# A change to a kernel

A Trainium2 kernel in raw Bass. Each change is traced through the code before it is run; then its result is given, and at the end why.

## The inputs

From the reference program:

~~~python
kernel_name = 'mk_decoder_postln_d1_seqx_r8_5a9664'
~~~

The reference program's inputs, by name, type and shape:

~~~text
x: float32 [64, 64, 128]
ctx_1024: float32 [64, 64, 128]
L0_attn_mask: bool [4, 256]
L0_attn_W_qk: float32 [128, 1024]
L0_attn_W_v: float32 [128, 128]
L0_attn_W_out: float32 [128, 128]
L0_attn_b_out: float32 [128]
L0_attn_conv: float32 [8, 21]
L0_xattn_w_igate: float32 [4, 384]
L0_xattn_b_igate: float32 [4]
L0_xattn_w_fgate: float32 [4, 384]
L0_xattn_b_fgate: float32 [4]
L0_xattn_ln_weight: float32 [128]
L0_ffn_shared_up: float32 [1, 128, 512]
L0_ffn_shared_down: float32 [1, 512, 128]
L0_ffn_routed_up: float32 [8, 128, 512]
L0_ffn_routed_down: float32 [8, 512, 128]
L0_ffn_router_w: float32 [128, 8]
~~~

## The kernel

This version passes the check below. Parts that the changes do not touch are left out, as marked.

~~~python
import concourse.bass as bass
from concourse import mybir
from contextlib import ExitStack
F32 = mybir.dt.float32
F32R = mybir.dt.float32r
BF16 = mybir.dt.bfloat16
I32 = mybir.dt.int32
ALU = mybir.AluOpType
ACT = mybir.ActivationFunctionType
AX = mybir.AxisListType
P = 128
B, S, D = 64, 64, 128
NT = B * S // P
GT = 4
NG = NT // GT
# ... lines 16 to 19 left out
NH, DH = 4, 32
FF, E = 512, 8
FC = FF // P
# ... lines 23 to 29 stand in the diff
DUMP = 9
REG = B * S + P
NR = NG // 2
RT = 2 * GT
BIG = 1e30
LN_EPS = 1e-5
N_CONST, N_TABLES, N_MASK = 16, 23, 17
class Steps:
    def __init__(self, eng, sem):
        self.eng, self.sem, self.base, self.n = eng, sem, 0, 0
    def __call__(self, ins):
        self.n += 1
        ins.then_inc(self.sem, 1)
        self.eng.wait_ge(self.sem, self.base + self.n)
    def start(self, base):
        self.base, self.n = base, 0
# ... lines 46 to 48 left out
def spread(ap, shape):
    return ap.unsqueeze(len(shape) - 1).broadcast_to(shape)
def decoder_layer(nc, x, ctx_in, w_qk, w_v, w_out, b_out, conv, w_ig, b_ig, w_fg, b_fg, ln_w,
                  sh_up, sh_down, ro_up, ro_down, router_w, out):
    es = ExitStack()
    def sb(name, shape, dt=F32):
        return es.enter_context(nc.sbuf_tensor(name, shape, dt))
# ... lines 56 to 58 left out
    bank = [pair[:, n, :] for n in range(2)]
# ... lines 60 to 64 left out
    slots = nc.dram_tensor("slots", (E * REG + FILL_TILES * P, ROW), F32, kind="Internal").ap()
    routed = nc.dram_tensor("routed", (2 * B * S + DUMP * P, D), F32, kind="Internal").ap()
    tkr = sb("tkr", [P, NT, ROW])
    tok = tkr[:, :, 0:D]
    x2T = sb("x2T", [P, NT * P])
# ... lines 70 to 74 left out
    onesb = sb("onesb", [P, P], BF16)
    trib = sb("trib", [P, P], BF16)
# ... lines 77 to 89 left out
    HR = P // GT
    wg = [sb(f"wg{n}", [P, 2, HR]) for n in range(2)]
# ... lines 92 to 97 left out
    zbuf = sb("zbuf", [P, max(H * W, NT * ROW)])
    z = [a[:, 0:H * W].rearrange("p (h w) -> p h w", h=H) for a in (zbuf, wup)]
    tk1 = zbuf[:, 0:NT * ROW].rearrange("p (t r) -> p t r", r=ROW)
# ... lines 101 to 126 left out
    arow = sb("arow", [P, P])
# ... lines 128 to 132 left out
    al = [sb(f"al{n}", [P, GT, 2, S]) for n in range(2)]
# ... lines 134 to 151 left out
    mvf = sb("mvf", [P, NT, 2])
    lnf = sb("lnf", [P, NT])
    rstdf = sb("rstdf", [P, NT])
    shift = sb("shift", [P, NT])
    lg = sb("lg", [P, RT, E])
    m8 = sb("m8", [P, RT])
    cand = sb("cand", [P, RT, E])
    hot = sb("hot", [P, 2, RT, E])
    hotb = sb("hotb", [P, RT, E], BF16)
    psum_e = sb("psum_e", [P, RT])
    p2nd = sb("p2nd", [P, RT])
    io_e = sb("io_e", [P, E])
    io_128 = sb("io_128", [1, NT])
# ... lines 165 to 175 stand in the diff
    cnt = sb("cnt", [1, E])
    padi = sb("padi", [1, E], I32)
    gt = sb("gt", [1, E, NT])
# ... lines 179 to 185 stand in the diff
    tau0 = sb("tau0", [1, LATE])
    tcmp = sb("tcmp", [1, LATE, E])
    texp = sb("texp", [1, LATE])
# ... lines 189 to 203 left out
    const_p const_v wq_ok read_ok gwT_ps gw_ok vsteps xT_ps xT_ok xhi_ok xlo_ok
    wqlo_ok z_ps z_ok s_ps v_ps v_ok logit_ok exp_ok pT_ps pT_ok av_ps o_ok oT_ps oT_ok pr_ps
    res_ok stat_ok mv_ok lnv_ok rstd_ok x1_ok asteps cs_ok x1T_ps x1T_ok cT_ps cT_ok g_ps
# ... lines 207 to 213 stand in the diff
    ld_xr = [sem(f"ld_xr{n}") for n in range(NX)]
    sc_y = [sem(f"sc_y{n}") for n in range(4)]
    ld_y = [sem(f"ld_y{n}") for n in range(NG)]
    scat = [sem(f"scat{n}") for n in range(NR)]
# ... lines 218 to 222 left out
    D_TILES = [(1, g + 1) for g in range(NG - 3)] + [(0, NG - 3), (4, NG - 2), (0, NG - 2)]
    def total(t):
        g, k = t // GT, t % GT
# ... lines 226 to 233 stand in the diff
    @block.sync
    def _(sp):
        def load_x(g):
            r = slice(g * GT, g * GT + GT)
# ... lines 238 to 258 left out
        for n in range(FILL_TILES // DUMP):
            rows = slice(E * REG + n * DUMP * P, E * REG + (n + 1) * DUMP * P)
# ... lines 261 to 269 left out
        def second_copy(g):
            r = slice(g * GT, g * GT + GT)
            sp.wait_ge(s["x2_ok"], GT * g + GT)
            if g > 0:
                sp.wait_ge(s["tk_ok"], 16 * g)
            sp.dma_start(tk1[:, r, 0:D], tok[:, r, :]).then_inc(s["tk_ok"], 16)
        for g in range(5):
            context(g)
        sp.wait_ge(s["iota_ok"], 1)
# ... lines 279 to 283 left out
        def load_slots(t, n):
            row = sp.value_load(toffi[0:1, bass.ds(t, 1)], min_val=0, max_val=E * REG + (SLOT_TILES - 1) * P)
# ... lines 286 to 291 left out
        sp.wait_ge(s["toff_ok"], 1)
        for b in range(NR // 2):
            sp.wait_ge(scat[b], 16 * 2 * RT)
        for n in range(NX):
            load_slots(n, n)
        sp.wait_ge(s["cnt_ok"], 1)
        for e in range(E):
            row = sp.value_load(padi[0:1, e:e + 1], min_val=0, max_val=E * REG - P)
            sp.dma_start(slots[bass.ds(row, P), :], slots[E * REG + e * P:E * REG + e * P + P, :]).then_inc(s["st_pad"], 16)
        slot_loop(1, EARLY // NX)
        sp.wait_ge(s["toff_ok"], 2)
        sp.wait_ge(s["st_pad"], 16 * E)
        for b in range(NR // 2, NR):
            sp.wait_ge(scat[b], 16 * 2 * RT)
# ... lines 306 to 311 left out
        for g in range(NG):
            r = slice(g * GT, g * GT + GT)
            if g >= 2:
                sp.wait_ge(ld_y[max(g - 3, 0)], 32)
            for k, y in enumerate((y0, y1)):
                sp.dma_start(y[:, r, :], routed[k * B * S:(k + 1) * B * S, :].rearrange("(p t) d -> p t d", t=NT)[:, r, :])\
                    .then_inc(ld_y[g], 16)
        for g in range(NG):
            r = slice(g * GT, g * GT + GT)
# ... lines 321 to 325 left out
    def _(pool):
        st = Steps(pool, s["const_p"])
# ... lines 328 to 333 left out
        def bias_in(g):
            r = g4(g * GT) if not isinstance(g, int) else slice(g * GT, g * GT + GT)
            pool.wait_ge(s["ld_attn"], 16 * 3)
            pool.wait_ge(s["xT_ps"], g + 1)
            pool.tensor_tensor(tok[:, r, :], tok[:, r, :], bout[:, :].unsqueeze(1).broadcast_to([P, GT, D]), ALU.add)\
                .then_inc(s["tokb_ok"], 1)
        st(pool.memset(ident[:, :], 0.0))
        st(pool.affine_select(out=ident[:, :], in_=ident[:, :], compare_op=ALU.not_equal, fill=1.0,
                              base=0, pattern=[[-1, P]], channel_multiplier=1))
        st(pool.memset(flip[:, :], 0.0))
        st(pool.affine_select(out=flip[:, :].rearrange("p (a s) -> p a s", a=2), in_=flip[:, :].rearrange("p (a s) -> p a s", a=2),
                              compare_op=ALU.not_equal, fill=1.0, base=1 - S, pattern=[[0, 2], [1, S]], channel_multiplier=1))
        st(pool.memset(trib[:, :], 1.0))
        st(pool.affine_select(out=trib[:, :], in_=trib[:, :], compare_op=ALU.is_gt, fill=0.0, base=0,
                              pattern=[[1, P]], channel_multiplier=-1))
        st(pool.memset(cen[:, :], -1.0 / DH))
        for h in range(NH):
            v = cen[:, h * DH:(h + 1) * DH]
            st(pool.affine_select(out=v, in_=v, compare_op=ALU.is_ge, fill=0.0, base=-h * DH, pattern=[[0, DH]], channel_multiplier=1))
            st(pool.affine_select(out=v, in_=v, compare_op=ALU.is_ge, fill=0.0, base=(h + 1) * DH - 1, pattern=[[0, DH]], channel_multiplier=-1))
        st(pool.tensor_tensor(cen[:, :], cen[:, :], ident[:, :], ALU.add))
        st(pool.iota(io_e[:, :], [[-1, E]], base=E, channel_multiplier=0, allow_small_or_imprecise_dtypes=True))
        st(pool.iota(io_128[:, :], [[P, NT]], base=0, channel_multiplier=0, allow_small_or_imprecise_dtypes=True))
# ... lines 357 to 363 stand in the diff
        bias_in(1)
        st(pool.memset(prefill[:, :, :], 0.0))
        pool.iota(prefill[:, :, :].bitcast(I32)[:, :, DEST], [[P, DUMP]], base=2 * B * S,
                  channel_multiplier=1).then_inc(s["pre_ok"], 1)
# ... lines 368 to 370 left out
        key = ident[:, :].rearrange("p (i r) -> p i r", i=GT)[:, :, HR // 2:HR]
        tiles = [P, 2 * GT, GT, HR // 2]
        for q in range(2):
            mst(pool.tensor_copy(al[q][:, :, :, :].rearrange("p k a (i r) -> p (k a) i r", i=GT),
                                 key.unsqueeze(1).broadcast_to(tiles)))
        for a in range(2):
            mst(pool.tensor_scalar(drop_s[:, a, :].rearrange("p (i r) -> p i r", i=GT), key, BIG, None, ALU.mult))
        mst(pool.tensor_scalar(drop_s[:, :, 0], drop_s[:, :, 0], -BIG, None, ALU.add))
        pool.wait_ge(s["gw_ok"], 1)
        mst(pool.tensor_scalar(emul[:, :], onlymask[:, :], -1.0, None, ALU.add))
        mst(pool.tensor_scalar(row[:, NH:2 * NH], row[:, NH:2 * NH], onlymask[:, 0:1], None, ALU.add))
        for q in range(2):
            for k in range(GT):
                r = slice(k * HR, k * HR + 2 * NH)
                mst(pool.tensor_scalar(al[q][r, k, :, :], al[q][r, k, :, :], a_add[r, 0:1], None, ALU.add))
        pool.wait_ge(s["ld_small"], 16 * 4)
        mst(pool.tensor_scalar(onlymask[:, :], onlymask[:, :], -2.0 * BIG, None, ALU.mult))
        mst(pool.tensor_tensor(bi[:, :], bi[:, :], onlymask[:, :], ALU.add))
# ... lines 389 to 392 left out
        def weighted(g):
            pool.wait_ge(s["h_ok"], 2 * g + 2)
            if g > 0:
                pool.wait_ge(s["res1_ok"], g)
            pool.tensor_tensor(hlw[:, :, :].rearrange("p (k h) d -> p k (h d)", k=GT),
                               hst[g % 2][:, :, :].rearrange("p (k h) d -> p k (h d)", k=GT),
                               lnw[:, :].unsqueeze(1).broadcast_to([P, GT, D]), ALU.mult).then_inc(s["hlw_ok"], 1)
        def scatter(n):
            t, k = n // 2, n % 2
            g = t // GT
            if n % (2 * GT) == 0:
                pool.wait_ge(s["slot_ok"], g // 2 + 1)
# ... lines 405 to 414 stand in the diff
            scatter(first + 2)
            pool.wait_ge(s["u_ps"], GT * g + 1)
            scatter(first + 3)
            pool.wait_ge(s["dd_ps"], GT * g + 4)
            scatter(first + 4)
            pool.wait_ge(s["u_ps"], GT * g + 2)
            scatter(first + 5)
            pool.wait_ge(s["lg_ps"], g - 1)
            scatter(first + 6)
# ... lines 424 to 430 stand in the diff
            scatter(first + 1)
            pool.wait_ge(s["shk_ps"], 3 * (g - 1) + 2)
            scatter(first + 2)
            pool.wait_ge(s["shd_ps"], g)
            scatter(first + 3)
# ... lines 436 to 446 stand in the diff
        scatter(first + 1)
        pool.wait_ge(s["shu_ps"], FC + FC)
        scatter(first + 2)
        pool.wait_ge(s["shk_ps"], 2)
        scatter(first + 3)
        pool.wait_ge(s["shd_ps"], 1)
        scatter(first + 4)
        pool.wait_ge(s["lg_ps"], NG - 1)
        scatter(first + 5)
# ... lines 456 to 458 left out
        scatter(IN_LOOP - 2)
        pool.wait_ge(s["shd_ps"], NG)
        scatter(IN_LOOP - 1)
        def rows_out(t, n):
            pause(pool, s["y_ok"], t + 1, s["passed_pool"])
            pool.indirect_dma_start(routed, bass.IndirectOffsetOnAxis(ap=xr[n][:, :].bitcast(I32)[:, DEST:DEST + 1], axis=0),
# ... lines 465 to 472 stand in the diff
        for n in range(SLOT_TILES % NX):
            rows_out(SLOT_TILES - SLOT_TILES % NX + n, n)
    @block.scalar
    def _(act):
# ... lines 477 to 501 left out
        def v_evac(g, first):
# ... lines 503 to 505 left out
            for half in range(2):
                r = slice(half * S, half * S + S)
                act.activation(vblk[r, :, half, 0:DV], bank[7][r, :].rearrange("p (n d) -> p n d", d=DV),
# ... lines 509 to 515 left out
        def queries(g, h):
            r = slice(h * DH, (h + 1) * DH)
            act.activation(qblk[g % 2][r, :, h, :], x_bank(g)[r, :].rearrange("p (n s) -> p n s", s=S),
                           ACT.Copy).then_inc(s["qblk_ok"], 1)
        def values(g):
            act.wait_ge(s["vc_ps"], g + 1)
# ... lines 522 to 604 left out
        group_a(0, 0, True, first=True)
# ... lines 606 to 617 left out
        def x2_keep(g):
            act.wait_ge(s["x2T_ps"], g + 1)
            act.activation(x2T[:, g * W:(g + 1) * W], bank[2][:, :], ACT.Copy).then_inc(s["x2e_ok"], 1)
        def probabilities(r):
            act.wait_ge(s["lmax_ok"], r + 1)
            act.activation(lg[:, :, :], lg[:, :, :], ACT.Exp).then_inc(s["lexp_ok"], 1)
# ... lines 624 to 627 left out
        def decays(g, k):
            act.wait_ge(s["dd_ps"], GT * g + k + 1)
# ... lines 630 to 632 left out
        def heads_keep(g):
            act.wait_ge(s["nrm_ok"], g + 1)
            if g >= 2:
                act.wait_ge(s["hlw_ok"], g - 1)
# ... lines 637 to 650 left out
        def group_b(g):
            now, before, last = 0 <= g < NG, 0 <= g - 1 < NG, 0 <= g - 2 < NG
# ... lines 653 to 658 stand in the diff
                decays(g, 0)
            if before:
                squares(g - 1)
            if last:
# ... lines 663 to 665 left out
            if after:
# ... lines 667 to 670 left out
            if before:
# ... lines 672 to 677 left out
            if after:
                queries(g + 1, 2)
                queries(g + 1, 3)
            if last:
# ... lines 682 to 684 left out
            if after:
                maxima(g + 1)
            if second:
                turned_ctx(g + 2)
# ... lines 689 to 695 stand in the diff
        def x2_high(g):
            if g >= 2:
                act.wait_ge(s["shu_ps"], FC * (g - 1))
            act.wait_ge(s["x2e_ok"], g + 1)
# ... lines 700 to 730 left out
        probabilities(NR - 1)
# ... lines 732 to 744 left out
        def last_rstd(g):
            r = slice(g * GT, g * GT + GT)
# ... lines 747 to 750 left out
        def last_act(g):
            act.wait_ge(s["shift_ok"], min(g + 1, NG - 1))
# ... lines 753 to 762 left out
    def _(pe):
        mm = pe.matmul
        def warm(n):
            for _ in range(n):
                mm(bank[4][:, 0:P], ident[:, :], ident[:, :], start=True, stop=True)
        def filler(b, n):
            for _ in range(n):
                mm(bank[b][:, 0:P], ident[:, :], ident[:, :], start=True, stop=True)
# ... lines 771 to 782 left out
        def z_mm(g, h):
# ... lines 784 to 788 left out
            mm(bank[4 + h % 2][:, :], wq_hi[:, h, :], xh[:, :], start=True, stop=False)
            mm(bank[4 + h % 2][:, :], wq_lo[:, h, :], xh[:, :], start=False, stop=False)
            mm(bank[4 + h % 2][:, :], wq_hi[:, h, :], xl[:, :], start=False, stop=True).then_inc(s["z_ps"], 1)
        def proj(g, k):
            pe.wait_ge(s["oT_ok"], GT * g + k + 1)
            mm(bank[2 + k % 2][:, 264:264 + D], oT[:, :], wo[:, :], start=True, stop=True).then_inc(s["pr_ps"], 1)
# ... lines 795 to 837 left out
        def group_a(g):
            more, first, last = g + 1 < NG, g == 0, g == NG - 1
# ... lines 840 to 843 left out
            if last:
                pe.wait_ge(s["const_p"], N_CONST)
# ... lines 846 to 877 left out
            if last:
# ... lines 879 to 882 left out
            if last:
# ... lines 884 to 890 left out
            if last:
# ... lines 892 to 909 left out
        def centred(g):
            for k in range(GT):
                m = mm(c_bank(g)[:, k * P:(k + 1) * P], cT[g % 2][:, k * P:(k + 1) * P], cen[:, :], start=True, stop=True)
            m.then_inc(s["vc_ps"], 1)
        def gates(g):
# ... lines 915 to 918 left out
            for ty in range(2):
                for n, src in enumerate((xTp[g % 2], cT[g % 2])):
                    for k in range(GT):
                        m = mm(bank[7][k * HR:(k + 1) * HR, ty * P:(ty + 1) * P], wg[n][:, ty, :], src[:, k * P:(k + 1) * P],
                               start=(n == 0), stop=(n == 1), skip_group_check=True)
            m.then_inc(s["g_ps"], 1)
        pe.wait_ge(s["const_p"], 2)
# ... lines 926 to 932 left out
        for h in range(H):
# ... lines 934 to 938 left out
            if h == 5:
                pe.wait_ge(s["const_p"], 4)
                pe.wait_ge(s["ld_hank"], 16)
                mm(bank[2][:, :], flip[:, :], hankel.rearrange("p h s -> p (h s)"), start=True, stop=True).then_inc(s["hank_ps"], 1)
# ... lines 943 to 952 left out
        pe.wait_ge(s["read_ok"], NT)
# ... lines 954 to 964 left out
        def qk(g, k):
            q, t = g % 2, GT * g + k
            if t >= 2:
# ... lines 968 to 974 stand in the diff
                mm(bk[a * S:(a + 1) * S, 0:256], cT[q][:, k * P + a * S:k * P + a * S + S],
                   qblk[q][:, 2 * k + a, :, :], start=True, stop=True)
            for a in range(2):
                m = mm(bk[a * S:(a + 1) * S, 256:512], al[q][:, k, a, :], rh[q][:, a, :, :], start=True, stop=True)
            m.then_inc(s["dd_ps"], 1)
        def av(g, k):
            q = g % 2
            if k == 0:
# ... lines 983 to 988 stand in the diff
                    r = slice(a * S, (a + 1) * S)
                    c = (k % 2) * 132 + h * 33
                    m = mm(bank[5 + k // 2][r, c:c + 33], cmat[r, k % 2, h * S:(h + 1) * S],
                           vals[q][r, k, h, :], start=True, stop=True)
            m.then_inc(s["u_ps"], 1)
        def x2_turn(g):
# ... lines 995 to 1002 stand in the diff
        def router(g):
            pe.wait_ge(s["x2e_ok"], g + 1)
            for k in range(GT):
                m = mm(bank[2][:, k * E:(k + 1) * E], x2T[:, g * W + k * P:g * W + (k + 1) * P], rw[:, :], start=True, stop=True)
# ... lines 1007 to 1020 stand in the diff
                    pe.wait_ge(s["sh_ok"], FC * (g - 1) + c + 1)
                if c == 0:
                    pe.wait_ge(s["xlo_ok"], NG + 2 + g)
                u, f = bank[SH_BANK[c]][:, :], slice(c * P, (c + 1) * P)
                mm(u, sup_hi[:, f], x2_hi[g % 2], start=True, stop=False)
                mm(u, sup_lo[:, f], x2_hi[g % 2], start=False, stop=False)
                mm(u, sup_hi[:, f], x2_lo[g % 2], start=False, stop=True).then_inc(s["shu_ps"], 1)
        def group_b(g):
            now, last = 0 <= g < NG, 0 <= g - 2 < NG
            after, second = 0 <= g + 1 < NG, 0 <= g + 2 < NG
            if now:
                floors(g)
                qk(g, 0)
                qk(g, 1)
            if after:
# ... lines 1036 to 1043 stand in the diff
                pe.wait_ge(s["floor_ok"], NG)
                sh_up_mm(0, [2])
            if now:
                qk(g, 2)
                av(g, 0)
            if last:
                x2_turn(g - 2)
            if now:
                qk(g, 3)
            if now:
                av(g, 1)
# ... lines 1055 to 1060 stand in the diff
                pe.wait_ge(s["qblk_ok"], NH * NG)
                sh_up_mm(0, [0])
            if g == NG - 1:
                pe.wait_ge(s["c_ok"], NT - 1)
                sh_up_mm(0, [3])
            if last:
# ... lines 1067 to 1071 left out
        pe.wait_ge(s["res_ok"], NT + GT)
        for g in range(NG):
            group_b(g)
        def sh_down_mm(g):
# ... lines 1076 to 1078 left out
            for k in range(GT):
                for c in range(FC):
                    m = mm(bank[4 + g % 2][:, k * D:(k + 1) * D], shT[g % 2][:, c, k * P:(k + 1) * P], sdn[:, c, :],
                           start=(c == 0), stop=(c == FC - 1))
                m.then_inc(s["shk_ps"] if k < GT - 1 else s["shd_ps"], 1)
        pe.wait_ge(s["c_ok"], NT)
# ... lines 1085 to 1088 left out
        ranks(NR - 2)
# ... lines 1090 to 1099 left out
        ranks(NR - 1)
# ... lines 1101 to 1110 left out
        def up(t, n):
# ... lines 1112 to 1115 left out
            for c in range(FC):
                m = mm(bank[2 + n % 2][:, c * P:(c + 1) * P], wst[:, n % 2, c * P:(c + 1) * P], xrT[:, n % 2, :],
                       start=True, stop=True)
            m.then_inc(s["up_ps"], 1)
        def down(t, n):
# ... lines 1121 to 1124 left out
            for c in range(FC):
                m = mm(bank[6 + n % 2][:, 0:D], hT[:, n % 2, c * P:(c + 1) * P],
# ... lines 1127 to 1135 left out
        def base_in(g):
# ... lines 1137 to 1144 left out
            mm(bank[FIN_BANK[g]][:, :], ident[:, :], tok[:, g * GT:g * GT + GT, :], start=True, stop=False, skip_group_check=True)
        def sums(g):
            r = slice(g * GT, g * GT + GT)
            pe.wait_ge(ld_y[g], 32)
            mm(bank[FIN_BANK[g]][:, :], ident[:, :], y0[:, r, :], start=False, stop=False, skip_group_check=True)
            mm(bank[FIN_BANK[g]][:, :], ident[:, :], y1[:, r, :], start=False, stop=True, skip_group_check=True).then_inc(s["tot_ps"], 1)
        pe.wait_ge(s["sh_ok"], FC * NG)
        sh_down_mm(NG - 1)
        pe.wait_ge(s["toff_ok"], 1)
# ... lines 1154 to 1162 left out
        pe.wait_ge(s["toff_ok"], 2)
# ... lines 1164 to 1173 left out
    def _(dve):
        tt, tsc, stt = dve.tensor_tensor, dve.tensor_scalar, dve.scalar_tensor_tensor
        dve.sem_inc(s["res_ok"], GT)
        dve.sem_inc(s["pT_ok"], 1)
        st = Steps(dve, s["vsteps"])
# ... lines 1179 to 1182 left out
        dve.tensor_copy(cpad[:, 0:lo], cin[:, 0:1].broadcast_to([H, lo])).then_inc(s["cpad_ok"], 1)
        dve.tensor_copy(cpad[:, lo + nn:P], cin[:, nn - 1:nn].broadcast_to([H, P - lo - nn])).then_inc(s["cpad_ok"], 1)
        st(dve.memset(eps[:, :], LN_EPS))
        st(dve.memset(onesb[:, :], 1.0))
# ... lines 1187 to 1191 left out
        tt(xT_lo[0][:, :], bank[7][:, :], xT_hi[0][:, :], ALU.subtract).then_inc(s["xlo_ok"], 1)
        for w in range(2):
            for e in range(2):
                dve.wait_ge(s["wq_ok"], 2 * w + e + 1)
                stt(wq_cut[1][:, w, :, e, :], wqk_cut[:, w, :, e, :], DQ ** -0.5 if w == 0 else 1.0, wq_cut[0][:, w, :, e, :],
                    ALU.mult, ALU.subtract).then_inc(s["wqlo_ok"], 1)
        for q in range(2):
            st(dve.memset(vals[q][:, :, :, DH:DH + 1], 1.0))
# ... lines 1200 to 1207 stand in the diff
        dve.wait_ge(s["gwT_ps"], 1)
        st(dve.tensor_copy(gwT[:, :, :], bank[6][:, 0:24].rearrange("p (a b) -> p a b", a=3)))
        st(tt(gwT[:, 1, :], gwT[:, 1, :], gwT[:, 2, :], ALU.add))
        for n in range(2):
            for ty, cols in ((0, NH), (1, 0)):
                st(dve.tensor_copy(wg[n][:, ty, :].rearrange("p (j h) -> p j h", h=NH),
                                   gwT[:, n, cols:cols + NH].unsqueeze(1).broadcast_to([P, HR // NH, NH])))
        dve.wait_ge(s["const_p"], 2)
        st(dve.tensor_reduce(row[:, :], ident[:, :].rearrange("p (k r) -> p r k", k=GT)[:, 0:2 * NH, :], AX.X, ALU.add))
        st(dve.tensor_reduce(a_add[:, :], row[:, NH:2 * NH], AX.X, ALU.add))
        st(tsc(a_add[:, :], a_add[:, :], -1.0, None, ALU.mult))
        st(dve.tensor_reduce(onlymask[:, :], ident[:, :].rearrange("p (i r) -> p i r", i=GT)[:, :, HR // 2:HR], AX.XY, ALU.add))
# ... lines 1220 to 1223 left out
        def layernorm(g, mv_sem, rstd_sem, src, dst, done):
            dve.wait_ge(rstd_sem, g + 1)
            for k in range(GT):
                tsc(dst[:, k, :], src[:, k, :], mv[:, k, 0:1], rstd[:, k:k + 1],
                    ALU.subtract, ALU.mult).then_inc(done, 1)
        def scores(g, k, st):
            dve.wait_ge(s["s_ps"], GT * g + k + 1)
            p3 = prob[:, k, :].rearrange("p (h j) -> p h j", h=H)
            tt(prob[:, k, :].rearrange("p (e x) -> p e x", e=2), pair[:, :, 0:256],
               bias[:, :, :].rearrange("p (e c) j -> p e (c j)", e=2), ALU.add).then_inc(s["read_ok"], 1)
            dve.wait_ge(s["read_ok"], GT * g + k + 1)
            st(dve.tensor_reduce(negmax[:, k, :], p3, AX.X, ALU.max))
            tt(p3, p3, spread(negmax[:, k, :], [P, H, S]), ALU.subtract).then_inc(s["logit_ok"], 1)
        def head_out(g, k, st):
# ... lines 1238 to 1240 left out
            tt(o[:, :].rearrange("p (h d) -> p h d", h=H), u[:, :, 0:DV],
               spread(rden[:, k, :], [P, H, DV]), ALU.mult).then_inc(s["o_ok"], 1)
        def residual(g, k):
# ... lines 1244 to 1246 left out
            tt(res[:, k, :], bank[2 + k % 2][:, 264:264 + D], tok[:, g * GT + k, :], ALU.add).then_inc(s["res_ok"], 1)
# ... lines 1248 to 1256 left out
        ist = Steps(dve, s["igsteps"])
        I_STEPS = 4
        def front_rows(g):
            ist.start(g * I_STEPS)
            if g == 0:
                dve.wait_ge(s["mask_ok"], N_MASK)
            dve.wait_ge(s["flog_ok"], g + 1)
# ... lines 1264 to 1269 stand in the diff
                dve.wait_ge(s["rh_ok"], NH * g)
            ist(dve.tensor_tensor_scan(amax[:, :], drop_s[:, :, :].rearrange("p a s -> p (a s)"), arow[:, :], 0.0,
# ... lines 1272 to 1282 stand in the diff
            if not first:
                head_out(g - 1, 3, ast)
# ... lines 1285 to 1294 left out
            scores(g, 3, ast)
            head_out(g, 2, ast)
# ... lines 1297 to 1303 stand in the diff
        with dve.Fori(1, NG - 1) as g:
            group_a(g)
        group_a(NG - 1, last=True)
# ... lines 1307 to 1311 left out
        dve.wait_ge(s["const_p"], N_CONST)
        bst = Steps(dve, s["bsteps"])
        def score(g, k):
            t = GT * g + k
            dve.wait_ge(s["decay_ok"], t + 1)
            if t >= 2:
                dve.wait_ge(s["u_ps"], t - 1)
            stt(cmat[:, k % 2, :], bank[3 + k % 2][:, 0:256], DH ** -0.5, decay[:, k % 2, :],
                ALU.mult, ALU.mult).then_inc(s["c_ok"], 1)
        def normaliser(g):
            dve.wait_ge(s["u_ps"], GT * g + GT)
# ... lines 1323 to 1330 left out
        def logits_out(g):
            if g >= 2 and g % 2 == 0:
                dve.wait_ge(s["hotb_ok"], g // 2)
            pause(dve, s["lg_ps"], g + 1, s["passed_dve"])
            dve.tensor_copy(lg[:, (g % 2) * GT:(g % 2) * GT + GT, :], bank[2][:, 0:GT * E].rearrange("p (k e) -> p k e", k=GT)).then_inc(s["lg_ok"], 1)
        def variance(g):
            dve.wait_ge(s["hsq_ok"], 2 * g + 2)
            bst(dve.tensor_reduce(hva[:, :], hsq[:, :, :], AX.X, ALU.add))
            dve.wait_ge(s["nsq_ok"], g + 1)
            stt(hva[:, :], hva[:, :], 1.0 / DH, nsq[:, :], ALU.mult, ALU.add).then_inc(s["hva_ok"], 1)
        def residual_b(g):
            dve.wait_ge(s["hrs_ok"], g + 1)
            dve.wait_ge(s["hlw_ok"], g + 1)
            tt(hlw[:, :, :], hlw[:, :, :], spread(hrs[:, :], [P, GT * NH, DH]), ALU.mult).then_inc(s["hn_ok"], 1)
            dve.wait_ge(s["hn_ok"], g + 1)
            h3 = hlw[:, :, :].rearrange("p (k h) d -> p k (h d)", k=GT)
            tt(res[:, :, :], h3, tok[:, g4(g * GT), :], ALU.add).then_inc(s["res1_ok"], 1)
            dve.wait_ge(s["res1_ok"], g + 1)
        def moments_b(g):
            for k in range(GT):
                m = dve.bn_stats(stats[:, k, :], res[:, k, :])
            m.then_inc(s["lnd_ok"], 1)
            pause(dve, s["lnd_ok"], g + 1, s["passed_dve"])
            for k in range(GT):
                dve.bn_aggr(mv[:, k, :], stats[:, k, :]).then_inc(s["mv1_ok"], 1)
        def x2_out(g):
            layernorm(g, s["mv1_ok"], s["rstd1_ok"], res, tok[:, g * GT:g * GT + GT, :], s["x2_ok"])
        r = Steps(dve, s["rsteps"])
        full = [P, RT, E]
        first_expert = io_e[:, :].unsqueeze(1).broadcast_to(full)
        def route_logits(b):
            dve.wait_ge(s["lg_ok"], 2 * b + 2)
            r(dve.tensor_reduce(m8[:, :], lg[:, :, :], AX.X, ALU.max))
            tt(lg[:, :, :], lg[:, :, :], spread(m8[:, :], full), ALU.subtract).then_inc(s["lmax_ok"], 1)
        def route_choice(b):
            dve.wait_ge(s["lexp_ok"], b + 1)
            if b > 0:
                dve.wait_ge(s["rank_ps"], b)
                dve.wait_ge(s["slot_ok"], b)
            r(stt(cand[:, :, :], lg[:, :, :], 1.0, first_expert, ALU.is_equal, ALU.mult))
            r(dve.tensor_reduce(m8[:, :], cand[:, :, :], AX.X, ALU.max))
            r(tt(hot[:, 0, :, :], cand[:, :, :], spread(m8[:, :], full), ALU.is_equal))
            r(dve.tensor_reduce(psum_e[:, :], lg[:, :, :], AX.X, ALU.add))
        def route_second(b):
            r(stt(lg[:, :, :], hot[:, 0, :, :], -2.0, lg[:, :, :], ALU.mult, ALU.add))
            r(dve.tensor_reduce(p2nd[:, :], lg[:, :, :], AX.X, ALU.max))
# ... lines 1377 to 1399 stand in the diff
            r(tt(gt[:, :, :], spread(cnt[:, :], [1, E, NT]), edge[:, :].unsqueeze(1).broadcast_to([1, E, NT]), ALU.is_gt))
            r(dve.tensor_reduce(ntile[:, :], gt[:, :, :], AX.X, ALU.add))
        def table(lo, n, tau):
            tiles, to = [1, n, E], slice(lo, lo + n)
            r(tt(tcmp[:, 0:n, :], ctile[:, :].unsqueeze(1).broadcast_to(tiles), spread(io_tau[:, 0:n], tiles), ALU.is_le))
            r(dve.tensor_reduce(texp[:, 0:n], tcmp[:, 0:n, :], AX.X, ALU.add))
            r(tsc(texp[:, 0:n], texp[:, 0:n], float(E - 1), None, ALU.min))
            r(dve.tensor_copy(texpi[:, to], texp[:, 0:n]))
            r(tt(tcmp[:, 0:n, :], tcmp[:, 0:n, :], skip[:, :].unsqueeze(1).broadcast_to(tiles), ALU.mult))
# ... lines 1409 to 1419 stand in the diff
            r(tsc(capf[:, 1:E + 1], ctile[:, :], float(EARLY), None, ALU.min))
            r(dve.memset(used[:, E:E + 1], 0.0))
            r(tt(used[:, 0:E], capf[:, 1:E + 1], capf[:, 0:E], ALU.subtract))
            r(tt(more[:, :], used[:, 1:E + 1], used[:, 0:E], ALU.subtract))
# ... lines 1424 to 1431 stand in the diff
            r(dve.tensor_tensor_scan(ctile[:, :], one8[:, :], ntile[:, :], 0.0, ALU.mult, ALU.add))
            r(tt(ntile[:, :], more[:, :], ntile[:, :], ALU.subtract))
            r(tsc(skip[:, :], ntile[:, :], float(P), float(REG), ALU.mult, ALU.add))
            dve.wait_ge(s["toff_ok"], 1)
            table(EARLY, LATE, tau0)
        def base(g):
            dve.wait_ge(s["shd_ps"], g + 1)
            dve.wait_ge(scat[g // 2], 16 * 2 * RT)
            dve.wait_ge(s["tk_ok"], 16 * (g + 1))
            tg = tok[:, g * GT:g * GT + GT, :]
            stt(tg, tg, 2.0, bank[4 + g % 2][:, :].rearrange("p (k d) -> p k d", k=GT),
                ALU.mult, ALU.add).then_inc(s["base_ok"], 1)
        def group_b(g):
            now, before, last, after = 0 <= g < NG, 0 <= g - 1 < NG, 0 <= g - 2 < NG, 0 <= g + 1 < NG
# ... lines 1446 to 1479 stand in the diff
                logits_out(g - 2)
            if chosen:
# ... lines 1482 to 1485 left out
                normaliser(g)
            if chosen:
# ... lines 1488 to 1496 stand in the diff
                dve.wait_ge(s["shu_ps"], FC * (g - 1))
            tt(x2_lo[g % 2], x2T[:, g * W:(g + 1) * W], x2_hi[g % 2], ALU.subtract).then_inc(s["xlo_ok"], 1)
        dve.wait_ge(s["const_p"], N_TABLES)
        for g in range(NG):
            group_b(g)
            if g == 2:
                dve.wait_ge(s["xhi_ok"], NG + 1)
                tt(sup_lo[:, :], sup[:, :], sup_hi[:, :], ALU.subtract).then_inc(s["xlo_ok"], 1)
            if g == NG - 3:
# ... lines 1506 to 1514 stand in the diff
        moments_b(NG - 1)
        base(0)
        x2_out(NG - 1)
        base(1)
        x2_low(4)
        logits_out(NG - 1)
        route_logits(NR - 1)
        x2_low(5)
# ... lines 1523 to 1532 stand in the diff
        base(4)
        late_table()
        base(5)
# ... lines 1536 to 1543 left out
        def y_out(t, n, times):
# ... lines 1545 to 1547 left out
            tsc(yr[n % 4][:, :], bank[6 + n % 2][:, 0:D], xr[n % NX][:, GATE:GATE + 1], None,
                ALU.mult).then_inc(s["y_ok"], 1)
# ... lines 1550 to 1557 left out
        dve.wait_ge(s["toff_ok"], 2)
# ... lines 1559 to 1567 left out
        base(NG - 2)
        base(NG - 1)
# ... lines 1570 to 1574 left out
        def statistics(g):
# ... lines 1576 to 1581 left out
            pause(dve, s["stat_ok"], NT + g + 1, s["passed_dve"])
            for k in range(GT):
                dve.bn_aggr(mvf[:, g * GT + k, :], stats[:, k, :]).then_inc(s["mv2_ok"], 1)
        def shifts(g):
            r = slice(g * GT, g * GT + GT)
            dve.wait_ge(s["rstd2_ok"], g + 1)
            stt(shift[:, r], mvf[:, r, 0], -1.0, rstdf[:, r], ALU.mult, ALU.mult).then_inc(s["shift_ok"], 1)
        def fourth(g, lo, hi):
            if g != NG - 2:
                dve.wait_ge(s["fina_ok"], A_TILES[g][1])
            for t in range(g * GT + lo, g * GT + hi):
                m = tsc(fin[:, t, :], total(t), mvf[:, t, 0:1], rstdf[:, t:t + 1], ALU.subtract, ALU.mult)
# ... lines 1594 to 1625 left out
~~~

## The check

Each version is built for the chip and then run in the instruction-level simulator with its race detector on. The run must end, and the outputs must be finite and agree with the reference within bounds. A version can fail by a data race, a semaphore race, a deadlock, NaN or inf, wrong values, a read of memory that it has not written, or a refusal by the build. The simulator fills memory that was never written with NaN and refuses most reads of bytes that still belong to an earlier tile.

## Change 1, to the kernel above

~~~diff
--- before.py
+++ after.py
@@ -23,7 +23,8 @@
 FILL_TILES = 2 * NT + E
 SLOT_TILES = FILL_TILES - 1
 EARLY = 24
-IN_LOOP = 56
+IN_B = 22
+IN_LOOP = IN_B + 32
 LATE = SLOT_TILES - EARLY
 ROW = D + 2
 GATE, DEST = D, D + 1
@@ -165,11 +166,8 @@
     io_full = sb("io_full", [1, NT])
     io_tau = sb("io_tau", [1, LATE])
     io_reg = sb("io_reg", [1, E])
-    rk = sb("rk", [P, 2, RT, E])
-    ext = sb("ext", [P, E, RT + 1])
-    cume = sb("cume", [P, E, RT + 1])
-    segm = sb("segm", [P, E, RT + 1])
-    sl = sb("sl", [P, RT, E])
+    cum = sb("cum", [1, NR + 1, E])
+    one_row = sb("one_row", [1, P])
     sel = sb("sel", [P, 2, RT, E])
     slot = sb("slot", [P, 2, NT], I32)
     one8 = sb("one8", [1, E])
@@ -179,7 +177,6 @@
     ntile = sb("ntile", [1, E])
     ctile = sb("ctile", [1, E])
     skip = sb("skip", [1, E])
-    half = sb("half", [1, E])
     capf = sb("capf", [1, E + 1])
     used = sb("used", [1, E + 1])
     more = sb("more", [1, E])
@@ -207,7 +204,7 @@
     vc_ps nrm_ok nsq_ok fabs_ok fexp_ok flog_ok igsteps al_ok rh_ok mrow_ok emx_ok floor_ok qblk_ok
     vals_ok dd_ps decay_ok c_ok u_ps h_ok hsq_ok hva_ok hn_ok hln_ok hrs_ok res1_ok mv1_ok lnv1_ok
     rstd1_ok x2_ok bsteps x2T_ps lg_ps lg_ok lmax_ok lexp_ok tokb_ok lnd_ok fl_ps hlw_ok
-    tk_ok x2e_ok shift_ok rsteps hotb_ok rank_ps rk_ok slot_ok cnt_ok toff_ok st_pad iota_ok
+    tk_ok x2e_ok shift_ok rsteps hotb_ok rank_ps cum_ok slot_ok cnt_ok toff_ok st_pad iota_ok
     pre_ok mask_ok shu_ps sh_ok shd_ps shk_ps base_ok xr_ps xrT_ok up_ps wst_ok hT_ok y_ps y_ok passed_pool
     passed_dve passed_act passed_pe mv2_ok lnv2_ok rstd2_ok fina_ok find_ok tot_ps st_fin st_out""".split()
     s = {n: sem(n) for n in names}
@@ -226,8 +223,8 @@
         return bank[FIN_BANK[g]][:, k * D:(k + 1) * D]
     def x_bank(g):
         return bank[4 if g == 0 else 0]
-    def rank_bank(r):
-        return bank[2 if r < NR - 2 else 6]
+    def places(r):
+        return bank[5 if r < NR - 2 else 6][:, 264:264 + (RT + 1) * E]
     def c_bank(g):
         return bank[5 if g == 0 else 1]
     block = es.enter_context(nc.Block())
@@ -357,7 +354,7 @@
         st(pool.iota(io_reg[:, :], [[REG, E]], base=0, channel_multiplier=0, allow_small_or_imprecise_dtypes=True))
         st(pool.iota(io_full[:, :], [[P, NT]], base=P - 1, channel_multiplier=0, allow_small_or_imprecise_dtypes=True))
         st(pool.iota(io_tau[:, :], [[1, LATE]], base=0, channel_multiplier=0, allow_small_or_imprecise_dtypes=True))
-        st(pool.iota(ext[:, :, 0], [[REG, E]], base=0, channel_multiplier=0, allow_small_or_imprecise_dtypes=True))
+        st(pool.iota(cum[:, 0, :], [[REG, E]], base=0, channel_multiplier=0, allow_small_or_imprecise_dtypes=True))
         st(pool.iota(tkr[:, :, :].bitcast(I32)[:, :, DEST], [[1, NT]], base=0, channel_multiplier=NT))
         bias_in(0)
         x_lo(1, 1)
@@ -405,10 +402,43 @@
                 pool.wait_ge(s["tk_ok"], 16 * (g + 1))
             pool.indirect_dma_start(slots, bass.IndirectOffsetOnAxis(ap=slot[:, k, t:t + 1], axis=0),
                                     (tkr, tk1)[k][:, t, :], None).then_inc(scat[g // 2], 16)
+        def keys(g):
+            pool.wait_ge(s["igsteps"], 4 * g + 3)
+            if g > 1:
+                pool.wait_ge(s["dd_ps"], GT * (g - 1))
+                pool.wait_ge(s["hlw_ok"], g - 1)
+            for k in range(GT):
+                r = slice(k * HR, k * HR + NH)
+                pool.tensor_copy(al[g % 2][r, k, :, :].rearrange("p a s -> p (a s)"), arow[r, :]).then_inc(s["al_ok"], 1)
+            pool.wait_ge(s["al_ok"], GT * (g + 1))
+        def fifth():
+            weighted(3)
+            keys(5)
+            pool.wait_ge(s["lg_ps"], 3)
+            scatter(0)
+            pool.wait_ge(s["u_ps"], GT * 5)
+            scatter(1)
         def in_group(g):
-            first = 2 * GT * (g - 5)
+            first = 2 + 6 * (g - 5)
             pool.wait_ge(s["dd_ps"], GT * g + 1)
             scatter(first)
+            weighted(g - 1)
+            pool.wait_ge(s["vc_ps"], g + 2)
+            scatter(first + 1)
+            pool.wait_ge(s["u_ps"], GT * g + 1)
+            scatter(first + 2)
+            pool.wait_ge(s["dd_ps"], GT * g + 4)
+            scatter(first + 3)
+            keys(g + 1)
+            pool.wait_ge(s["lg_ps"], g - 1)
+            scatter(first + 4)
+            pool.wait_ge(s["u_ps"], GT * g + 4)
+            scatter(first + 5)
+        def in_last():
+            g, first = NG - 1, 14
+            pool.wait_ge(s["dd_ps"], GT * g + 1)
+            scatter(first)
+            weighted(g - 1)
             pool.wait_ge(s["dd_ps"], GT * g + 2)
             scatter(first + 1)
             pool.wait_ge(s["dd_ps"], GT * g + 3)
@@ -424,7 +454,7 @@
             pool.wait_ge(s["u_ps"], GT * g + 4)
             scatter(first + 7)
         def in_shared(g):
-            first = 2 * GT * 3 + 2 + 4 * (g - 1)
+            first = IN_B + 2 + 4 * (g - 1)
             pool.wait_ge(s["shu_ps"], FC * g + 2)
             scatter(first)
             pool.wait_ge(s["shu_ps"], FC * g + FC)
@@ -436,11 +466,16 @@
         pool.wait_ge(s["s_ps"], NT)
         pool.iota(tk1[:, :, :].bitcast(I32)[:, :, DEST], [[1, NT]], base=B * S, channel_multiplier=NT).then_inc(s["iota_ok"], 1)
         pool.wait_ge(s["iota_ok"], 1)
-        for g in range(1, NG + 1):
+        keys(1)
+        for g in range(1, 4):
             weighted(g - 1)
-            if 5 <= g < NG:
-                in_group(g)
-        first = 2 * GT * 3
+            keys(g + 1)
+        fifth()
+        in_group(5)
+        in_group(6)
+        in_last()
+        weighted(NG - 1)
+        first = IN_B
         pool.wait_ge(s["shu_ps"], FC + 2)
         scatter(first)
         pool.wait_ge(s["x2T_ps"], NG - 1)
@@ -465,8 +500,8 @@
                                     yr[n % 4][:, :], None).then_inc(sc_y[n % 4], 16)
         for t in range(2 * NX):
             rows_out(t, t % NX)
-            if t % 2 == 0 and IN_LOOP + t // 2 < 2 * NT:
-                scatter(IN_LOOP + t // 2)
+            if t % 3 < 2 and IN_LOOP + t - t // 3 < 2 * NT:
+                scatter(IN_LOOP + t - t // 3)
         with pool.Fori(2, SLOT_TILES // NX) as i:
             for n in range(NX):
                 rows_out(NX * i + n, n)
@@ -653,6 +688,8 @@
             after, second = 0 <= g + 1 < NG, 0 <= g + 2 < NG
             if now:
                 floors(g)
+            if g >= 4 and g % 2 == 0:
+                probabilities((g - 4) // 2)
             if before:
                 heads_keep(g - 1)
             if now:
@@ -689,7 +726,7 @@
             if g == NG - 1:
                 x2_high(2)
                 rsqrt_x(g - 1)
-            if g >= 3 and g % 2 == 1:
+            if g == NG - 1:
                 probabilities((g - 3) // 2)
             if second:
                 turned_x(g + 2)
@@ -968,7 +1005,7 @@
                 pe.wait_ge(s["c_ok"], t - 1)
             if k == 0:
                 pe.wait_ge(s["qblk_ok"], NH * g + NH)
-                pe.wait_ge(s["al_ok"], g + 1)
+                pe.wait_ge(s["al_ok"], GT * (g + 1))
                 pe.wait_ge(s["rh_ok"], NH * (g + 1))
             bk = bank[3 + k % 2]
             for a in range(2):
@@ -983,6 +1020,9 @@
                 pe.wait_ge(s["vals_ok"], g + 1)
             if g > 0 and k % 2 == 0:
                 pe.wait_ge(s["hsq_ok"], 2 * g - 1 + k // 2)
+            if k == 0 and g >= 5 and g % 2 == 1:
+                pe.wait_ge(s["slot_ok"], (g - 3) // 2)
+                pe.wait_ge(s["cum_ok"], (g - 3) // 2)
             pause(pe, s["c_ok"], GT * g + k + 1, s["passed_pe"])
             for h in range(NH):
                 for a in range(2):
@@ -995,8 +1035,6 @@
             pe.wait_ge(s["x2_ok"], GT * g + GT)
             if g > 0:
                 pe.wait_ge(s["lg_ok"], g)
-            if g >= 2:
-                pe.wait_ge(s["rk_ok"], min(g // 2, NR - 2))
             for k in range(GT):
                 m = pe.transpose(bank[2][:, k * P:(k + 1) * P], tok[:, g * GT + k, :], ident[:, :])
             m.then_inc(s["x2T_ps"], 1)
@@ -1007,14 +1045,20 @@
             m.then_inc(s["lg_ps"], 1)
         def ranks(r):
             pe.wait_ge(s["hotb_ok"], r + 1)
-            if r < NR - 2:
-                pe.wait_ge(s["lg_ok"], 2 * r + 2)
-            else:
+            if r >= NR - 2:
                 pe.wait_ge(s["hsq_ok"], 2 * NG)
-                pe.wait_ge(s["rk_ok"], r)
-            hb = hotb[:, :, :].rearrange("p t e -> p (t e)")
-            mm(rank_bank(r)[:, 0:RT * E], trib[:, :], hb, start=True, stop=True)
-            mm(rank_bank(r)[:, RT * E:2 * RT * E], onesb[:, :], hb, start=True, stop=True).then_inc(s["rank_ps"], 1)
+            if r > 0:
+                pe.wait_ge(s["cum_ok"], r)
+                pe.wait_ge(s["slot_ok"], r)
+            to = places(r)
+            mm(to, one_row[:, :], cum[:, r, :].unsqueeze(1).broadcast_to([1, RT + 1, E]), start=True, stop=False,
+               skip_group_check=True)
+            mm(to[:, 0:RT * E], trib[:, :], hotb[:, :, :].rearrange("p t e -> p (t e)"), start=False, stop=False,
+               skip_group_check=True)
+            for t in range(RT):
+                m = mm(to[:, (t + 1) * E:(RT + 1) * E], onesb[:, :], hotb[:, t, :].unsqueeze(1).broadcast_to([P, RT - t, E]),
+                       start=False, stop=t == RT - 1, skip_group_check=True)
+            m.then_inc(s["rank_ps"], 1)
         def sh_up_mm(g, chunks=range(FC)):
             for c in chunks:
                 if g >= 1:
@@ -1036,8 +1080,6 @@
                 gates(g + 1)
             if after:
                 centred(g + 1)
-            if g >= 4 and g % 2 == 0:
-                ranks((g - 4) // 2)
             if g == NG - 1:
                 pe.wait_ge(s["vals_ok"], NG)
                 sh_up_mm(0, [1])
@@ -1055,6 +1097,10 @@
                 av(g, 2)
             if second:
                 turn_ctx(g + 2)
+            if g == 4:
+                pe.wait_ge(s["const_p"], N_TABLES)
+            if g >= 4 and g % 2 == 0:
+                ranks((g - 4) // 2)
             if g == NG - 2:
                 pe.wait_ge(s["ld_sh"], 32)
                 pe.wait_ge(s["xlo_ok"], NG + 1)
@@ -1200,8 +1246,7 @@
         st(dve.memset(keep_s[:, :, :], 1.0))
         st(dve.memset(keep_s[:, :, 0], 0.0))
         st(dve.memset(neps[:, :], LN_EPS ** 0.5 * 1e-6))
-        st(dve.memset(segm[:, :, :], 1.0))
-        st(dve.memset(segm[:, :, 0], 0.0))
+        st(dve.memset(one_row[:, :], 1.0))
         dve.sem_inc(s["const_v"], 1)
         dve.wait_ge(s["ld_small"], 16 * 4)
         st(tsc(lnw[:, :], lnw[:, :], 1.0, None, ALU.add))
@@ -1264,6 +1309,8 @@
             ist(stt(logf[:, :], fpre[:, :], 0.0, flog[:, :], ALU.min, ALU.subtract))
             ist(dve.tensor_tensor_scan(cumf[:, :], keep_s[:, :, :].rearrange("p a s -> p (a s)"), logf[:, :], 0.0,
                                        ALU.mult, ALU.add))
+            if g > 1:
+                dve.wait_ge(s["al_ok"], GT * g)
             ist(stt(arow[:, :], bank[7][:, P:2 * P], bi[:, 0:1], cumf[:, :], ALU.add, ALU.subtract))
         def front_max(g):
             if g > 0:
@@ -1272,11 +1319,10 @@
                                        ALU.add, ALU.max))
             tt(mrow[:, :], cumf[:, :], amax[:, :], ALU.add).then_inc(s["mrow_ok"], 1)
             assert ist.n == I_STEPS
-        def front_keys(g):
+        def front_keys():
             for k in range(GT):
                 r = slice(k * HR, k * HR + NH)
-                m = dve.tensor_copy(al[g % 2][r, k, :, :].rearrange("p a s -> p (a s)"), arow[r, :])
-            m.then_inc(s["al_ok"], 1)
+                dve.tensor_copy(al[0][r, k, :, :].rearrange("p a s -> p (a s)"), arow[r, :]).then_inc(s["al_ok"], 1)
         def group_a(g, first=False, last=False):
             ast.start(0 if first else g * A_STEPS - 1)
             scores(g, 0, ast)
@@ -1297,7 +1343,7 @@
             if last:
                 front_rows(0)
                 front_max(0)
-                front_keys(0)
+                front_keys()
             residual(g, 1)
             assert ast.n == A_STEPS - (1 if first else 0)
         group_a(0, first=True)
@@ -1377,23 +1423,18 @@
             r(tt(cand[:, :, :], lg[:, :, :], spread(p2nd[:, :], full), ALU.is_equal))
             r(tt(cand[:, :, :], cand[:, :, :], first_expert, ALU.mult))
             r(dve.tensor_reduce(m8[:, :], cand[:, :, :], AX.X, ALU.max))
+        def route_hot(b):
             r(tt(hot[:, 1, :, :], cand[:, :, :], spread(m8[:, :], full), ALU.is_equal))
             tt(hotb[:, :, :], hot[:, 0, :, :], hot[:, 1, :, :], ALU.add).then_inc(s["hotb_ok"], 1)
             c = slice(b * RT, b * RT + RT)
             r(dve.reciprocal(tkr[:, c, GATE], psum_e[:, :]))
             r(tt(tk1[:, c, GATE], p2nd[:, :], tkr[:, c, GATE], ALU.mult))
-        def rank_out(b):
+        def route_slots(b):
             dve.wait_ge(s["rank_ps"], b + 1)
-            dve.tensor_copy(rk[:, :, :, :].rearrange("p k t e -> p (k t e)"), rank_bank(b)[:, 0:2 * RT * E]).then_inc(s["rk_ok"], 1)
-        def route_cells(b):
-            dve.wait_ge(s["rk_ok"], b + 1)
-            fl = lambda a: a[:, :, :].rearrange("p e t -> p (e t)")
-            r(dve.tensor_copy(ext[:, :, 1:RT + 1], rk[:, 1, :, :].rearrange("p t e -> p e t")))
-            r(dve.tensor_tensor_scan(fl(cume), fl(segm), fl(ext), 0.0, ALU.mult, ALU.add))
-            r(dve.tensor_copy(ext[:, :, 0], cume[:, :, RT]))
-            r(tt(sl[:, :, :], rk[:, 0, :, :], cume[:, :, 0:RT].rearrange("p e t -> p t e"), ALU.add))
-        def route_slots(b):
-            r(tt(sel[:, :, :, :], sl[:, :, :].unsqueeze(1).broadcast_to([P, 2, RT, E]), hot[:, :, :, :], ALU.mult))
+            at = places(b)
+            dve.tensor_copy(cum[:, b + 1, :], at[0:1, RT * E:(RT + 1) * E]).then_inc(s["cum_ok"], 1)
+            r(tt(sel[:, :, :, :], at[:, 0:RT * E].rearrange("p (t e) -> p t e", e=E).unsqueeze(1).broadcast_to([P, 2, RT, E]),
+                 hot[:, :, :, :], ALU.mult))
             dve.tensor_reduce(slot[:, :, b * RT:b * RT + RT], sel[:, :, :, :], AX.X, ALU.max).then_inc(s["slot_ok"], 1)
         def tiles_of(rows, edge):
             r(tt(cnt[:, :], rows, io_reg[:, :], ALU.subtract))
@@ -1409,11 +1450,9 @@
             r(dve.tensor_reduce(toff[:, 0:n], tcmp[:, 0:n, :], AX.X, ALU.add))
             r(stt(toff[:, 0:n], tau[:, 0:n], float(P), toff[:, 0:n], ALU.mult, ALU.add))
             dve.tensor_copy(toffi[:, to], toff[:, 0:n]).then_inc(s["toff_ok"], 1)
-        def half_counts():
-            dve.wait_ge(s["slot_ok"], NR // 2)
-            r(dve.tensor_copy(half[:, :], cume[0:1, :, RT]))
         def early_table():
-            tiles_of(half[:, :], io_full)
+            dve.wait_ge(s["cum_ok"], NR // 2)
+            tiles_of(cum[:, NR // 2, :], io_full)
             r(dve.tensor_tensor_scan(ctile[:, :], one8[:, :], ntile[:, :], 0.0, ALU.mult, ALU.add))
             r(tsc(skip[:, :], ntile[:, :], -float(P), float(REG), ALU.mult, ALU.add))
             r(dve.memset(capf[:, 0:1], 0.0))
@@ -1424,8 +1463,8 @@
             r(tsc(tau0[:, :], io_tau[:, :], used[:, 0:1], None, ALU.add))
             table(0, EARLY, io_tau)
         def late_table():
-            dve.wait_ge(s["slot_ok"], NR)
-            last = cume[0:1, :, RT]
+            dve.wait_ge(s["cum_ok"], NR)
+            last = cum[:, NR, :]
             dve.tensor_copy(padi[:, :], last).then_inc(s["cnt_ok"], 1)
             tiles_of(last, io_128)
             r(tt(ntile[:, :], ntile[:, :], used[:, 0:E], ALU.subtract))
@@ -1446,34 +1485,30 @@
             placed, chosen = g >= 4 and g % 2 == 0, g >= 3 and g % 2 == 1
             if now:
                 score(g, 0)
-            if placed:
-                route_second((g - 4) // 2)
             if before:
                 variance(g - 1)
             if last:
                 x2_out(g - 2)
-            if placed:
-                rank_out((g - 4) // 2)
             if now:
                 score(g, 1)
+            if placed:
+                route_second((g - 4) // 2)
             if after:
                 front_rows(g + 1)
             if now:
                 score(g, 2)
+            if placed:
+                route_hot((g - 4) // 2)
             if after:
                 front_max(g + 1)
             if before:
                 residual_b(g - 1)
-            if placed:
-                route_cells((g - 4) // 2)
             if now:
                 score(g, 3)
-            if after:
-                front_keys(g + 1)
+            if before:
+                moments_b(g - 1)
             if placed:
                 route_slots((g - 4) // 2)
-            if before:
-                moments_b(g - 1)
             if g == NG - 1:
                 x2_low(2)
             if last:
@@ -1488,9 +1523,8 @@
                 route_choice((g - 3) // 2)
             if g == NG - 1:
                 route_second((g - 3) // 2)
+                route_hot((g - 3) // 2)
                 variance(g)
-            if placed and (g - 4) // 2 == NR // 2 - 1:
-                half_counts()
         def x2_low(g):
             dve.wait_ge(s["xhi_ok"], NG + 2 + g)
             if g >= 2:
@@ -1506,9 +1540,7 @@
                 x2_low(0)
             if g == NG - 2:
                 x2_low(1)
-        rank_out(NR - 2)
         logits_out(NG - 2)
-        route_cells(NR - 2)
         route_slots(NR - 2)
         residual_b(NG - 1)
         x2_low(3)
@@ -1523,10 +1555,9 @@
         base(2)
         route_choice(NR - 1)
         route_second(NR - 1)
-        rank_out(NR - 1)
+        route_hot(NR - 1)
         x2_low(6)
         base(3)
-        route_cells(NR - 1)
         route_slots(NR - 1)
         early_table()
         x2_low(7)
~~~

### Trace

1. Hunks in order.
- Constants: `IN_B = 22`, `IN_LOOP = 54` (was 56).
- SBUF: `rk`, `ext`, `cume`, `segm`, `sl`, `half` go; `cum` [1,5,8] and `one_row` [1,128] come.
- Semaphore `rk_ok` becomes `cum_ok`. `rank_bank` becomes `places`: bank 5 (r<2) or 6, columns 264..335.
- Pool: iota into `cum[:,0,:]`; new `keys`, `fifth`, `in_last`; `in_group` rewritten; `weighted` reordered; scatters renumbered; tail scatter on `t % 3 < 2`.
- ACT: `probabilities` for r=0,1 moves to the start of groups 4 and 6.
- PE: `al_ok` wait becomes 4(g+1); `av` gains `slot_ok`/`cum_ok` waits; `x2_turn` loses `rk_ok`; `ranks` becomes a 10-matmul accumulation and moves after `av(g,2)`.
- DVE: `one_row` memset; `al_ok` wait before `arow`; `front_keys` only for group 0; `route_hot` split off; `rank_out`/`route_cells` dropped; tables read `cum`; group order changed.

2. Numbers. NT=32, GT=4, NG=8, NR=4, RT=8, E=8. `places` is 9*8=72 columns. `av` in bank 5 or 6 ends at 132+99+33=264, so columns are disjoint, and 336 is under 512.

3. Does the accumulation compute the old slots? The K=1 matmul (`one_row` by `cum[:, r, :]` broadcast to [1,9,8]) starts the group and writes the running base. `trib` adds the within-tile exclusive rank (ones where column > partition) to blocks 0..7. For each t, `onesb` adds counts of tile t to blocks t+1..8: t=0 gives 8 blocks, t=7 gives one. Block t has base + earlier tiles + rank; block 8 has base + all. `cum[b+1]` from block 8 is the next base, region offset included, as `tiles_of` expects when it subtracts `io_reg`. Values stay below 33792, exact in fp32. By the Trainium skill's PSUM page, the first flag clears bits over the bank but not data, so `u` in columns 0..263 survives. The ten matmuls are consecutive on PE, so no other start intervenes. Closed.

4. Operands. `sel` takes one PSUM input and one SBUF input, which the PSUM page allows to VectorE. The `cum` copy stays on partition 0. Pool's `keys` touches only SBUF `arow` and `al`, same partitions k*32..k*32+3. Shapes match. Legal.

5. First writers. `one_row`: a stepped DVE memset, before `hotb_ok`, on which `ranks` waits. `cum` row 0: Pool iota under `const_p`; the step count stays equal because one iota replaces one, and PE waits `N_TABLES` at g==4. Rows 1..3: `cum_ok` >= r. `onesb` and `trib` are unchanged. Closed.

6. Can bank 5 collide? PE writes `places` in groups 4 and 6 after `av(g,0..2)`. Earlier readers: `av(4,0)` waited `hsq_ok` 7, so the previous group's first-half reads precede it. Readers of the new `u`: `normaliser(4)` waits `u_ps` 20, reached only by `av(4,3)`, which comes after `av(4,2)`; its call is in left-out lines beyond `ranks`, since the printed part up to `ranks` has only 0..2. ACT's `heads_keep` waits `nrm_ok`, after `normaliser`, itself after `route_slots` on DVE. So DVE reads bank 5 alone while PE goes to bank 6. Next PE write: `av(5,0)` waits `slot_ok` 1 and `cum_ok` 1; `av(7,0)` waits 2 and 2. `sel` is stepped before the slot reduction, so both reads are covered. Closed.

7. Bank 6 for r=2,3: `hsq_ok` 16 drains the heads, `slot_ok`/`cum_ok` cover the previous rank reads, and `down` into bank 6 comes after `toff_ok` 1, set after `route_slots(3)`. Bank 2 no longer holds ranks, so dropping the `rk_ok` wait in `x2_turn` loses nothing.

8. `al` and `arow`. Group 0: DVE adds 4 to `al_ok`. Pool `keys(1)` waits `igsteps` 7 = 4+3, the third step (`arow`) of group 1; then `al_ok` reaches 8. `keys(3)` waits 15, `dd_ps` 8, which means qk of group 1 done with `al[1]`. Last, `keys(7)` waits 31, `dd_ps` 24. DVE rewrites `arow` for g=2 after `al_ok` 8, for g=7 after 28: each after `keys(g-1)` has read. For g=1 the reader is DVE itself, and the stepped waits in `front_rows(1)` ahead of `arow` cover its copies. Can Pool's increments meet PE's wait for 4? They follow `igsteps` 7, produced by DVE after `front_keys` and after stepped waits. Closed.

9. Pool order for deadlock. Sequence: keys 1; weighted 0, keys 2; weighted 1, keys 3; weighted 2, keys 4; weighted 3, keys 5, scatter 0, 1; group 5; group 6; last; weighted 7. `front_rows(6)` in DVE group 5 needs `al_ok` 24: `keys(5)` precedes scatter 0. `front_rows(7)` in group 6 needs `keys(6)`, which waits `dd_ps` 24 and `igsteps` 27, both from group 5. `scatter(0)` needs `slot_ok` 1 from DVE group 4; `vc_ps` 7 comes from `centred(6)` in PE group 5. No cycle.

10. DVE/PE/ACT in group 4. `ranks(0)` needs `hotb_ok` 1, from `route_hot` after `score(4,2)`; that needs `u_ps` 17, `av(4,0)`, earlier on PE. `av(4,2)` needs c_ok 19, from that same score. `route_choice(0)` ends DVE group 3 and needs `probabilities(0)`, now behind ACT `floors(4)`; that depends on `front_max(4)`, already done in group 3. The body of `floors` is left out; its printed inputs show no return edge. `logits_out(2)` waits `hotb_ok` 1, issued earlier by DVE. No cycle.

11. Scatter count. Groups: 0,1; 2..7; 8..13; 14..21; then 22..27. `in_shared(2)` starts at 28; four each through g=7 gives 28..51 (the loop's range is left out, but the old constants 24+6=30 to 54 fix it as 2..7). Then 52, 53. Tail: t=0,1,3,4,6,7,9,10,12,13 gives 54..63; the old form needed t=14, so 2*NX >= 15 and t=13 is reached. All 64 once.

12. Later scatters against `base`. `base(2)` needs scatter 31, now behind `shd_ps` 2; it already needs 3. `base(4)` needs scatter 47, now behind `shd_ps` 6. `sh_down_mm(5)` writes bank 5, last read by `base(3)`, which precedes `base(4)`; `x2_low(6)` and `x2_low(7)` also precede. The exact waits of `sh_down_mm` are left out, but the bank dependence asks for no more. Scatter 48 needs `slot_ok` 4, set before `base(4)`. Closes on the printed lines.

13. Routing buffers. `hot` is rewritten by `route_choice` after `slot_ok` b; `lg` by `logits_out` after `hotb_ok`. In the tail, `logits_out(6)` precedes `route_slots(2)`; `ranks(2)` depends on neither. GATE columns are stepped before `slot_ok`, so scatters read them finished.

14. No fault found. The riskiest new access is the shared use of bank 5 by `places`, closed by the `slot_ok`/`cum_ok` waits in `av` and by `normaliser` waiting on `av(g,3)`. The remaining risk is in left-out tail lines on PE. The forecast is a pass.

Verdict before the run: it passes the check (chance of passing: 77 in 100).

### Result

The version failed with a data race.

~~~text
RaceCondition: Serialization hazard (Pool instruction with Q7 core 2 reading SBUF partitions 32-47 then Pool instruction with Q7 core 0 reading SBUF partitions 32-47): the earlier instruction completes at semaphore $252 >= 96 and engine Pool has only waited for $252 >= 0 when the current instruction issues; two Q7 cores both reading, or both writing, the same 16 SBUF partitions at the same time can corrupt data and hang the Pool engine (seen on trn2 hardware). Make the Pool engine wait for the earlier instruction's completion before it issues the current one.
Earlier instruction:
I-1115 :  PL DMACopy out=[dt.float32@slots_set:[[130, 43008], [1, 130]]] in=[dt.float32@zbuf_set+260:[[4160, 128], [1, 130]], dt.int32@slot_set+34:[[64, 128], [1, 1]], R[Pool_last_index_1113]] queue=qPoolDynamic mode=Copy oob_is_err=True cce_op=AluOpType.bypass single_packet=False ant_dge_precooked=False  update:S[scat0]+=16
Current instruction:
I-1120 :  PL TensorCopy out=[dt.float32@al0_set+16512:[[512, 4], [1, 128]]] in=[dt.float32@arow_set+4096:[[128, 4], [1, 128]]]  update:S[al_ok]++1
~~~

## Trying a fix

The first instruction is `scatter(5)`: its offsets are `slot` +34, so k = 1, t = 2. It is the sixth DMA on `scat[0]`, complete at 96. The second is the k = 1 copy of `keys(6)`, into `al[0]` at 16512 = 32*512 + 128. A Pool compute instruction counts its cores from the operand's start partition, so core 0 reads `arow` partitions 32-35, while core 2 may still be reading 32-47 for the scatter. `keys` waits for `hlw_ok`, which covers `weighted`, but nothing waits for `scat[0]`. The change's `keys(g + 1)` call in `in_group` sets this off; `keys(7)` repeats it behind scatter 11. `keys(1)` to `keys(5)` precede every scatter, and `keys` ends on `al_ok`. Pool must wait for all scatters issued before either call; waiting in `in_group` covers both and keeps the order.

~~~diff
--- before.py
+++ after.py
@@ -430,4 +430,5 @@
             pool.wait_ge(s["dd_ps"], GT * g + 4)
             scatter(first + 3)
+            pool.wait_ge(scat[0], 16 * (first + 4))
             keys(g + 1)
             pool.wait_ge(s["lg_ps"], g - 1)
~~~

The waits are 96 for g = 5 and 192 for g = 6, exactly the full counts of scatters 0 to 5 and 0 to 11, all on `scat[0]`. Later increments are issued after each wait, so no semaphore race arises. The issued DMAs need nothing further from Pool, so no cycle is added, and no memory is used. The remaining risk is a second fault in groups 6 and 7 or in the tail, which the stopped run did not reach. Chance of passing: 77 in 100.

The patched version passed the check.

The run confirms that waiting for 96 and 192 on `scat[0]` is enough for the check; the patched version was not run on a chip. The patch cures the fault and keeps `keys` on Pool. It gives up the overlap of scatters 0 to 5 with `keys(6)` and of scatters up to 11 with `keys(7)`. The second wait guards a pair that no run reported, and neither wait was tested alone.

## Why change 1 failed

The deciding rule, that two Q7 cores must not both read the same 16 partitions at once, comes from the message. The Trainium skill's GPSIMD page supplies that successive Pool instructions are no barrier between cores. Before the change, DVE made these copies. The Pool compute between scatters was `weighted`, whose operands start at partition 0, as the scatters' do. A chip is exposed too, since the hazard is real on trn2.

The trace in hindsight. Step 4 went wrong: "Pool's `keys` touches only SBUF `arow` and `al`, same partitions k*32..k*32+3. Shapes match. Legal." It checked memory and shape, and never which Q7 core serves each partition. Steps 8 and 9 then ordered `arow` and `al` between engines and looked for cycles. No step put `keys(g + 1)` beside the `scatter(first + 3)` in front of it on Pool. Step 14 then placed the remaining risk in left-out tail lines on PE, while the fault lay in printed Pool lines.

The printed `r = slice(k * HR, k * HR + NH)` with HR=32 shows starts 32, 64 and 96, while the scatter reads all 128 partitions. The `hlw_ok` wait in `keys` covers the preceding `weighted`, which made the missing `scat` wait visible by contrast. The patched version adds it in front of the call.

Step 9 also misstates a count: `keys(6)` waits for `dd_ps` 4·5=20, the end of group 4, not 24 from group 5. The 24 is the wait in front of `scatter(5)`. The no-cycle conclusion is unaffected.

To carry over. When work on a few partitions moves to Pool, check each operand's start partition against the Pool instructions still in flight, DMAs included: with different starts, different Q7 cores can serve the same 16 partitions. Where they do, and both read or both write those partitions, a completion wait or an explicit Pool drain is needed, even if both only read.
